# Phase-1 tail: the context transposes move ahead of the query transposes, and the gate projection is split into a context half and a query half

A Trainium2 kernel in raw Bass, reviewed for correctness before it was run.

## The reference

~~~python
import numpy as np
import jax
import jax.numpy as jnp
def _softmax(x, axis=-1):
    return jax.nn.softmax(x, axis=axis)
def _gelu(x):
    return jax.nn.gelu(x, approximate=True)
def _silu(x):
    return jax.nn.silu(x)
def _sigmoid(x):
    return jax.nn.sigmoid(x)
def _layernorm(x, axis=-1, eps=1e-05):
    m = jnp.mean(x, axis=axis, keepdims=True)
    v = jnp.var(x, axis=axis, keepdims=True)
    return (x - m) / jnp.sqrt(v + eps)
def _scatter_add(tgt, idx, src, axis=0):
    return tgt.at[idx].add(src)
def _segment_sum(src, seg, n):
    return jax.ops.segment_sum(src, seg, n)
kernel_name = 'mk_decoder_preln_d1_seqx_r4_4d487b'
def setup_inputs(seed: int=0):
    np.random.seed(seed)
    _w = jnp.asarray
    def _rec_inputs():
        import jax
        import jax.numpy as jnp
        _rk = jax.random.key(seed)
        x = -0.0003929 + 0.9999 * jax.random.normal(jax.random.fold_in(_rk, 1), (8, 256, 256), jnp.float32)
        _lenS = 256 - jax.random.randint(jax.random.fold_in(_rk, 7), (8,), 0, max(1, 256 // 4) + 1, jnp.int32)
        _lenS2 = 256 - jax.random.randint(jax.random.fold_in(_rk, 8), (8,), 0, max(1, 256 // 4) + 1, jnp.int32)
        _ctx_1024P = jax.random.normal(jax.random.fold_in(_rk, 11), (8, 16, 256), jnp.float32)
        _ctx_1024c = jax.random.dirichlet(jax.random.fold_in(_rk, 511), 0.3 * jnp.ones((16,), jnp.float32), (8, 256))
        _ctx_1024t = jnp.einsum('bsk,bkd->bsd', _ctx_1024c, _ctx_1024P)
        _ctx_1024t = _ctx_1024t * jax.lax.rsqrt(jnp.mean(jnp.square(_ctx_1024t)) + 1e-12) * 0.953939
        ctx_1024 = 2.81802e-05 + 1.00001 * (_ctx_1024t + 0.3 * jax.random.normal(jax.random.fold_in(_rk, 611), (8, 256, 256), jnp.float32))
        itok_SxS2_0_2016 = jax.random.randint(jax.random.fold_in(_rk, 12), (256, 256), 0, 2017, jnp.int32)
        return (x, ctx_1024, itok_SxS2_0_2016)
    x, ctx_1024, itok_SxS2_0_2016 = _rec_inputs()
    def _L0_attn_setup():
        import jax, jax.numpy as jnp
        import numpy as np
        H = 16
        key = jax.random.key(seed)
        ks = jax.random.split(key, 7)
        B, L, D, d = (1, 256, 256, 256 // H)
        s = 0.02
        return {'x': jax.random.normal(ks[0], (B, L, D), jnp.float32), 'Wq': jax.random.normal(ks[1], (D, D), jnp.float32) * s, 'Wk': jax.random.normal(ks[2], (D, D), jnp.float32) * s, 'Wv': jax.random.normal(ks[3], (D, D), jnp.float32) * s, 'Wo': jax.random.normal(ks[4], (D, D), jnp.float32) * s, 'gw': jax.random.normal(ks[5], (1, d), jnp.float32) * s, 'sw': jax.random.normal(ks[6], (1, d), jnp.float32) * s}
    _L0_attn_all = _L0_attn_setup()
    _L0_attn_in = {k: v for k, v in _L0_attn_all.items() if k in ('Wq', 'Wk', 'Wv', 'Wo', 'gw', 'sw')}
    del _L0_attn_all
    def _L0_xattn_setup():
        import jax, jax.numpy as jnp
        import numpy as np
        B, S, DIM, NH = (64, 64, 256, 8)
        DH = DIM // NH
        EPS = 1e-06
        LN_EPS = 1e-05
        def _make_hops(n):
            hops = np.zeros((n, n), dtype=np.int64)
            cur = 1
            for i in range(n):
                for j in range(i + 1, n):
                    hops[i, j] = cur
                    hops[j, i] = cur
                    cur += 1
            return (hops, cur)
        def _mlstm_forward(q, k, v, igate_w, igate_b, fgate_w, fgate_b, rpe, ln_w, ln_b, hops):
            Bq, Sq, _ = q.shape
            pos_emb = rpe[hops]
            gate_in = jnp.concatenate([q, k, v], axis=-1)
            ig = gate_in @ igate_w.T + igate_b
            fg = gate_in @ fgate_w.T + fgate_b
            ig = jnp.transpose(ig, (0, 2, 1))
            fg = jnp.transpose(fg, (0, 2, 1))
            qh = q.reshape(Bq, Sq, NH, DH).transpose(0, 2, 1, 3)
            kh = k.reshape(Bq, Sq, NH, DH).transpose(0, 2, 1, 3)
            vh = v.reshape(Bq, Sq, NH, DH).transpose(0, 2, 1, 3)
            log_f = jax.nn.log_sigmoid(fg)
            csum = jnp.cumsum(log_f, axis=-1)
            csum = jnp.concatenate([jnp.zeros((Bq, NH, 1), csum.dtype), csum], axis=-1)
            lfm = csum[:, :, :, None] - csum[:, :, None, :]
            ltr = jnp.tril(jnp.ones((Sq, Sq), dtype=bool))
            log_fg_matrix = jnp.where(ltr, lfm[:, :, 1:, 1:], -jnp.inf)
            log_D = log_fg_matrix + ig[:, :, None, :]
            max_log_D = jnp.max(log_D, axis=-1, keepdims=True)
            D = jnp.exp(log_D - max_log_D)
            k_scaled = kh / np.sqrt(DH).astype(np.float32)
            pe = pos_emb.reshape(Sq, Sq, NH, DH)
            k_hop = jnp.einsum('bhvc,vmhc->bhvm', qh, pe)
            qk = jnp.einsum('bhsd,bhtd->bhst', qh, k_scaled)
            C = (qk + k_hop) * D
            normalizer = jnp.maximum(jnp.abs(jnp.sum(C, axis=-1, keepdims=True)), jnp.exp(-max_log_D))
            Cn = C / (normalizer + EPS)
            h = Cn @ vh
            mu = jnp.mean(h, axis=-1, keepdims=True)
            var = jnp.mean(jnp.square(h - mu), axis=-1, keepdims=True)
            hn = (h - mu) / jnp.sqrt(var + LN_EPS)
            w = (1.0 + ln_w).reshape(NH, DH)
            b = ln_b.reshape(NH, DH)
            hn = hn * w[None, :, None, :] + b[None, :, None, :]
            return hn.transpose(0, 2, 1, 3).reshape(Bq, Sq, DIM)
        key = jax.random.key(seed)
        ks = jax.random.split(key, 8)
        hops_np, curnum = _make_hops(S)
        return {'q': jax.random.normal(ks[0], (B, S, DIM), dtype=jnp.float32), 'k': jax.random.normal(ks[1], (B, S, DIM), dtype=jnp.float32), 'v': jax.random.normal(ks[2], (B, S, DIM), dtype=jnp.float32), 'igate_w': jax.random.normal(ks[3], (NH, 3 * DIM), dtype=jnp.float32) * 0.02, 'igate_b': jax.random.normal(ks[4], (NH,), dtype=jnp.float32) * 0.1, 'fgate_w': jax.random.normal(ks[5], (NH, 3 * DIM), dtype=jnp.float32) * 0.02, 'fgate_b': jnp.linspace(3.0, 6.0, NH, dtype=jnp.float32), 'rpe': jax.random.normal(ks[6], (curnum, DIM), dtype=jnp.float32) * 0.02, 'ln_w': jax.random.normal(ks[7], (DIM,), dtype=jnp.float32) * 0.1, 'ln_b': jnp.zeros((DIM,), dtype=jnp.float32), 'hops': jnp.asarray(hops_np)}
    _L0_xattn_all = _L0_xattn_setup()
    _L0_xattn_in = {k: v for k, v in _L0_xattn_all.items() if k in ('igate_w', 'igate_b', 'fgate_w', 'fgate_b', 'rpe', 'ln_w', 'ln_b')}
    del _L0_xattn_all
    def _L0_ffn_setup():
        import jax, jax.numpy as jnp
        import numpy as np
        B, L, D, I, E, K = (2, 512, 256, 1024, 8, 2)
        LN_EPS = 1e-05
        def _layernorm(x, g, b):
            m = jnp.mean(x, axis=-1, keepdims=True)
            v = jnp.mean(jnp.square(x - m), axis=-1, keepdims=True)
            return (x - m) * jax.lax.rsqrt(v + LN_EPS) * g + b
        key = jax.random.key(seed)
        ks = jax.random.split(key, 4)
        return {'hidden_states': jax.random.normal(ks[0], (B, L, D), dtype=jnp.float32), 'rn_g': jnp.ones((D,), jnp.float32), 'rn_b': jnp.zeros((D,), jnp.float32), 'router_w': jax.random.normal(ks[1], (E, D), jnp.float32) * 0.02, 'router_b': jnp.zeros((E,), jnp.float32), 'ln_g': jnp.ones((E, D), jnp.float32), 'ln_b': jnp.zeros((E, D), jnp.float32), 'w1': jax.random.normal(ks[2], (E, D, I), jnp.float32) * 0.02, 'b1': jnp.zeros((E, I), jnp.float32), 'w2': jax.random.normal(ks[3], (E, I, D), jnp.float32) * 0.02, 'b2': jnp.zeros((E, D), jnp.float32)}
    _L0_ffn_all = _L0_ffn_setup()
    _L0_ffn_in = {k: v for k, v in _L0_ffn_all.items() if k in ('rn_g', 'rn_b', 'router_w', 'router_b', 'ln_g', 'ln_b', 'w1', 'b1', 'w2', 'b2')}
    del _L0_ffn_all
    return {'x': x, 'ctx_1024': ctx_1024, 'itok_SxS2_0_2016': itok_SxS2_0_2016, 'L0_attn_Wq': _L0_attn_in['Wq'], 'L0_attn_Wk': _L0_attn_in['Wk'], 'L0_attn_Wv': _L0_attn_in['Wv'], 'L0_attn_Wo': _L0_attn_in['Wo'], 'L0_attn_gw': _L0_attn_in['gw'], 'L0_attn_sw': _L0_attn_in['sw'], 'L0_xattn_igate_w': _L0_xattn_in['igate_w'], 'L0_xattn_igate_b': _L0_xattn_in['igate_b'], 'L0_xattn_fgate_w': _L0_xattn_in['fgate_w'], 'L0_xattn_fgate_b': _L0_xattn_in['fgate_b'], 'L0_xattn_rpe': _L0_xattn_in['rpe'], 'L0_xattn_ln_w': _L0_xattn_in['ln_w'], 'L0_xattn_ln_b': _L0_xattn_in['ln_b'], 'L0_ffn_rn_g': _L0_ffn_in['rn_g'], 'L0_ffn_rn_b': _L0_ffn_in['rn_b'], 'L0_ffn_router_w': _L0_ffn_in['router_w'], 'L0_ffn_router_b': _L0_ffn_in['router_b'], 'L0_ffn_ln_g': _L0_ffn_in['ln_g'], 'L0_ffn_ln_b': _L0_ffn_in['ln_b'], 'L0_ffn_w1': _L0_ffn_in['w1'], 'L0_ffn_b1': _L0_ffn_in['b1'], 'L0_ffn_w2': _L0_ffn_in['w2'], 'L0_ffn_b2': _L0_ffn_in['b2']}
def reference(x, ctx_1024, itok_SxS2_0_2016, L0_attn_Wq, L0_attn_Wk, L0_attn_Wv, L0_attn_Wo, L0_attn_gw, L0_attn_sw, L0_xattn_igate_w, L0_xattn_igate_b, L0_xattn_fgate_w, L0_xattn_fgate_b, L0_xattn_rpe, L0_xattn_ln_w, L0_xattn_ln_b, L0_ffn_rn_g, L0_ffn_rn_b, L0_ffn_router_w, L0_ffn_router_b, L0_ffn_ln_g, L0_ffn_ln_b, L0_ffn_w1, L0_ffn_b1, L0_ffn_w2, L0_ffn_b2):
    import jax
    import jax.numpy as jnp
    def _L0_attn_ref(x, Wq, Wk, Wv, Wo, gw, sw):
        import jax, jax.numpy as jnp
        import numpy as np
        H = 16
        B, L, D = x.shape
        d = D // H
        Q = (x @ Wq.T).reshape(B, L, H, d)
        K = (x @ Wk.T).reshape(B, L, H, d)
        V = (x @ Wv.T).reshape(B, L, H, d)
        KV = jnp.einsum('blhd,blhe->blhde', K, V)
        g = jax.nn.sigmoid(x.reshape(B, L, H, d) @ gw.T)
        g = jnp.clip(g, 1e-06, None)
        log_c = jnp.clip(jnp.cumsum(jnp.log(g), axis=1), -30.0, 30.0)
        Gc = (jnp.exp(log_c) + 1e-06)[..., None]
        R = jax.nn.silu(K @ sw.T)[..., None]
        S = jnp.cumsum(KV * R / Gc, axis=1) * Gc
        out = jnp.einsum('blhd,blhde->blhe', Q, S).reshape(B, L, D)
        return out @ Wo.T
    def _L0_xattn_ref(q, k, v, igate_w, igate_b, fgate_w, fgate_b, rpe, ln_w, ln_b, hops):
        import jax, jax.numpy as jnp
        import numpy as np
        B, S, DIM, NH = (64, 64, 256, 8)
        DH = DIM // NH
        EPS = 1e-06
        LN_EPS = 1e-05
        def _make_hops(n):
            hops = np.zeros((n, n), dtype=np.int64)
            cur = 1
            for i in range(n):
                for j in range(i + 1, n):
                    hops[i, j] = cur
                    hops[j, i] = cur
                    cur += 1
            return (hops, cur)
        def _mlstm_forward(q, k, v, igate_w, igate_b, fgate_w, fgate_b, rpe, ln_w, ln_b, hops):
            Bq, Sq, _ = q.shape
            pos_emb = rpe[hops]
            gate_in = jnp.concatenate([q, k, v], axis=-1)
            ig = gate_in @ igate_w.T + igate_b
            fg = gate_in @ fgate_w.T + fgate_b
            ig = jnp.transpose(ig, (0, 2, 1))
            fg = jnp.transpose(fg, (0, 2, 1))
            qh = q.reshape(Bq, Sq, NH, DH).transpose(0, 2, 1, 3)
            kh = k.reshape(Bq, Sq, NH, DH).transpose(0, 2, 1, 3)
            vh = v.reshape(Bq, Sq, NH, DH).transpose(0, 2, 1, 3)
            log_f = jax.nn.log_sigmoid(fg)
            csum = jnp.cumsum(log_f, axis=-1)
            csum = jnp.concatenate([jnp.zeros((Bq, NH, 1), csum.dtype), csum], axis=-1)
            lfm = csum[:, :, :, None] - csum[:, :, None, :]
            ltr = jnp.tril(jnp.ones((Sq, Sq), dtype=bool))
            log_fg_matrix = jnp.where(ltr, lfm[:, :, 1:, 1:], -jnp.inf)
            log_D = log_fg_matrix + ig[:, :, None, :]
            max_log_D = jnp.max(log_D, axis=-1, keepdims=True)
            D = jnp.exp(log_D - max_log_D)
            k_scaled = kh / np.sqrt(DH).astype(np.float32)
            pe = pos_emb.reshape(Sq, Sq, NH, DH)
            k_hop = jnp.einsum('bhvc,vmhc->bhvm', qh, pe)
            qk = jnp.einsum('bhsd,bhtd->bhst', qh, k_scaled)
            C = (qk + k_hop) * D
            normalizer = jnp.maximum(jnp.abs(jnp.sum(C, axis=-1, keepdims=True)), jnp.exp(-max_log_D))
            Cn = C / (normalizer + EPS)
            h = Cn @ vh
            mu = jnp.mean(h, axis=-1, keepdims=True)
            var = jnp.mean(jnp.square(h - mu), axis=-1, keepdims=True)
            hn = (h - mu) / jnp.sqrt(var + LN_EPS)
            w = (1.0 + ln_w).reshape(NH, DH)
            b = ln_b.reshape(NH, DH)
            hn = hn * w[None, :, None, :] + b[None, :, None, :]
            return hn.transpose(0, 2, 1, 3).reshape(Bq, Sq, DIM)
        return _mlstm_forward(q, k, v, igate_w, igate_b, fgate_w, fgate_b, rpe, ln_w, ln_b, hops)
    def _L0_ffn_ref(hidden_states, rn_g, rn_b, router_w, router_b, ln_g, ln_b, w1, b1, w2, b2):
        import jax, jax.numpy as jnp
        import numpy as np
        B, L, D, I, E, K = (2, 512, 256, 1024, 8, 2)
        LN_EPS = 1e-05
        def _layernorm(x, g, b):
            m = jnp.mean(x, axis=-1, keepdims=True)
            v = jnp.mean(jnp.square(x - m), axis=-1, keepdims=True)
            return (x - m) * jax.lax.rsqrt(v + LN_EPS) * g + b
        normed = _layernorm(hidden_states, rn_g, rn_b)
        logits = (jnp.einsum('bld,ed->ble', normed, router_w) + router_b).astype(jnp.float32)
        top_w, top_idx = jax.lax.top_k(logits, K)
        top_w = jax.nn.softmax(top_w, axis=-1).astype(hidden_states.dtype)
        onehot = jax.nn.one_hot(top_idx, E, dtype=top_w.dtype)
        combine = jnp.einsum('blke,blk->ble', onehot, top_w)
        out = jnp.zeros_like(hidden_states)
        for e in range(E):
            h = _layernorm(hidden_states, ln_g[e], ln_b[e])
            h = jax.nn.gelu(jnp.einsum('bld,di->bli', h, w1[e]) + b1[e], approximate=False)
            h = jnp.einsum('bli,id->bld', h, w2[e]) + b2[e]
            out = out + combine[..., e:e + 1] * h
        return out
    x = x + _L0_attn_ref(_layernorm(x, axis=-1), L0_attn_Wq, L0_attn_Wk, L0_attn_Wv, L0_attn_Wo, L0_attn_gw, L0_attn_sw)
    x = x + _L0_xattn_ref(_layernorm(x, axis=-1), ctx_1024, ctx_1024, L0_xattn_igate_w, L0_xattn_igate_b, L0_xattn_fgate_w, L0_xattn_fgate_b, L0_xattn_rpe, L0_xattn_ln_w, L0_xattn_ln_b, itok_SxS2_0_2016)
    x = x + _L0_ffn_ref(_layernorm(x, axis=-1), L0_ffn_rn_g, L0_ffn_rn_b, L0_ffn_router_w, L0_ffn_router_b, L0_ffn_ln_g, L0_ffn_ln_b, L0_ffn_w1, L0_ffn_b1, L0_ffn_w2, L0_ffn_b2)
    return x
_drawn_inputs = setup_inputs
def setup_inputs(seed=0):
    import zlib
    import numpy as np
    out = dict(_drawn_inputs(seed))
    spreads = {'L0_xattn_ln_b': (0.0, 0.1),
     'L0_ffn_rn_g': (1.0, 0.2),
     'L0_ffn_rn_b': (0.0, 0.1),
     'L0_ffn_router_b': (0.0, 0.1),
     'L0_ffn_ln_g': (1.0, 0.2),
     'L0_ffn_ln_b': (0.0, 0.1),
     'L0_ffn_b1': (0.0, 0.1),
     'L0_ffn_b2': (0.0, 0.1)}
    factors = {}
    for name, (base, spread) in spreads.items():
        noise = np.random.default_rng([zlib.crc32(name.encode()), seed]).standard_normal(out[name].shape)
        drawn = base * np.exp(spread * noise) if base else spread * noise
        out[name] = jnp.asarray(drawn.astype(out[name].dtype))
    for name, factor in factors.items():
        out[name] = (out[name] * factor).astype(out[name].dtype)
    return out
~~~

## The kernel before

This version passed the check below.

Parts that the change does not touch are left out, as marked.

~~~python
from contextlib import ExitStack
import numpy as np
import concourse.bass as bass
from concourse import mybir
from concourse.bass import ds
F32 = mybir.dt.float32
I32 = mybir.dt.int32
ALU = mybir.AluOpType
ACT = mybir.ActivationFunctionType
AX = mybir.AxisListType.X
P = 128
B, S, D = 8, 256, 256
T = B * S // P
HA, DA = 16, 16
HX, DX = 8, 32
E, I = 8, 1024
KC = D // P
HC = HA // KC
XC = HX // KC
LN_EPS = 1e-5
MLSTM_EPS = 1e-6
C_ID, C_TRI, C_TRIREV, C_ONE, C_BLK = 0, 128, 256, 384, 512
C_HM16, C_HM32, C_IOTA = 640, 648, 652
C_TOK, C_CNT, C_TILE, C_RESET, C_PAD, C_W = 660, 676, 692, 732, 860, 869
NT = 2 * B * S // P + E * (P - 1) // P
ROW = D + 1 + E
NBLK = 257
GRP = 8
NPRE = 64
NRING = 24
NFIRST = 6
NMIX = P // GRP
U_W = 17400
NGS = (NPRE + NRING) // GRP
# ... lines 35 to 68 left out
def build(nc, x_d, ctx_d, ctxr_d, idx_d, cst_d, wqT_d, wkT_d, wvT_d, woT_d, wk_d, gw_d, sw_d, wg_d, gb_d,
          rpe_d, lnw_d, lnb_d, rng_d, rnb_d, rw_d, rb_d, lg_d, lb_d, w1_d, b1_d, w2_d, b2_d, out_d):
    ctx = ExitStack()
    with ctx:
        phase = ExitStack()
        held = []
        def sem(name):
            h = phase.enter_context(nc.semaphore(name))
# ... lines 77 to 92 left out
        def sb(name, shape, dt=F32):
            return ctx.enter_context(nc.sbuf_tensor(name, shape, dt))
# ... lines 95 to 102 left out
        X = sb("X", [P, T, D])
        QT = sb("QT", [P, KC, B, S])
        KH = sb("KH", [P, (NBLK + 1) * HX * B])
        RING = sb("RING", [P, NRING * D])
        U = sb("U", [P, U_W])
        eps_ap = sb("eps", [P, 2])
        pad_v = sb("pad_v", [P, 8])
        PET = sb("PET", [P, 3, 512])
        GT = sb("GT", [P, 2, 2, HX, B])
        hopi = sb("hopi", [P, NBLK], I32)
        EX = sb("EX", [P, 2, HX * B])
        AT = sb("AT", [P, 2, HX * B])
        psum = [ctx.enter_context(nc.psum_tensor(f"ps{k}", [P, 512], F32)) for k in range(8)]
        slots = sb("slots", [P, 2 * T], I32)
        tile_e = sb("tile_e", [P, NT], I32)
        m_dram = nc.dram_tensor("run_max", [HX * B, S], F32).ap()
        rows_dram = nc.dram_tensor("slot_rows", [NT * P, ROW], F32).ap()
# ... lines 120 to 139 left out
        def passes(eng, step):
            with eng.Fori(0, B // 2 - 1) as i:
                step(i, False)
            step(B // 2 - 1, True)
        cu = Carve(U, U_W)
        ce = Carve(PET[:, :, :].rearrange("p a b -> p (a b)"), 3 * 512)
        wqT, wkT, woT = cu(KC, D), cu(KC, D), cu(KC, D)
        wvx = cu(KC, D + 2 * HA)
        wg6 = cu(6, 2 * HX)
        gbias = cu(2 * HX)
        gwc, swc, swb = cu(1), cu(1), cu(HC)
        xna = [ce(2, D) for _ in range(2)]
        xn = [cu(2, D) for _ in range(2)]
        xnT = [cu(KC, S) for _ in range(2)]
        qT = [cu(KC, S) for _ in range(2)]
        kT = [cu(KC, S) for _ in range(2)]
        ktok = [xn[u][:, 0, :] for u in range(2)]
        v2 = [[cu(HA, 2 * DA), cu(HA, 2 * DA)], [cu(HA, 2 * DA), ce(HA, 2 * DA)]]
        vx = [cu(2, D + 2 * HA) for _ in range(2)]
        am = [cu(2, 4, P) for _ in range(2)]
        sm = [cu(KC, P) for _ in range(2)]
        qblk = [cu(2, HC, P) for _ in range(2)]
        gcT = [qblk[u][:, 0, 0:4, :].rearrange("p a b -> p (a b)").rearrange("p (k s) -> p k s", k=KC)
               for u in range(2)]
        lgx = [qblk[u][:, 0, 4:8, :].rearrange("p a b -> p (a b)").rearrange("p (c h e) -> p c h e", c=2, e=DA)
               for u in range(2)]
        cx = [cu(2, D) for _ in range(2)]
        st = [cu(2, 6) for _ in range(2)]
        mv = [cu(2, 2) for _ in range(2)]
        rstd = [cu(2) for _ in range(2)]
        eg = [cu(2, 2 * HA) for _ in range(2)]
        lgg = [cu(2, HA) for _ in range(2)]
        gc = [cu(2, HA) for _ in range(2)]
        coef = [cu(2, HA) for _ in range(2)]
        wkN = qblk[0][:, 0, 0:4, :].rearrange("p a (b c) -> p (a b c)", b=1).rearrange("p (k n) -> p k n", k=KC)
        sp_on = ctx.enter_context(nc.semaphore("sp_on"))
        gat = [ctx.enter_context(nc.semaphore(f"gathered{k}")) for k in range(NGS)]
        ld_idx, ld_cst, ld_x, ld_w = sem("ld_idx"), sem("ld_cst"), sem("ld_x"), sem("ld_w")
        w_ready, w_full = sem("w_ready"), sem("w_full")
        ch_v, ch_a = sem("ch_v"), sem("ch_a")
        mv_r, rstd_r, xn_r = sems("mv_r"), sems("rstd_r"), sems("xn_r")
        mv2_r, rstd2_r, q_r = sems("mv2_r"), sems("rstd2_r"), sems("q_r")
        eg_r, g_r, lg_r, gc_r, vp_r = sems("eg_r"), sems("g_r"), sems("lg_r"), sems("gc_r"), sems("vp_r")
        qb_r, av_d, att_r, cx_r, gct_r, lgx_r = sems("qb_r"), sems("av_d"), sems("att_r"), sems("cx_r"), sems("gct_r"), sems("lgx_r")
        T_full, T_cp, P_full, P_cp = sems("T_full"), sems("T_cp"), sems("P_full"), sems("P_cp")
        S_full, S_cp = sems("S_full"), sems("S_cp")
        TU, PU, SU = 3, 10, 8
        T_XN, T_Q, T_CX = range(TU)
        P_QT, P_KT, P_V0, P_V1, P_KTOK, P_CUM, P_STATE, P_GCT, P_OUT, P_GATE = range(PU)
        def rows_of(n):
            if n < NFIRST or NFIRST + NRING <= n < NPRE + NRING:
                k = n if n < NFIRST else n - NRING
                return KH[:, k * D:(k + 1) * D]
            k = (n - NFIRST if n < NPRE else n - NPRE - NRING) % NRING
            return RING[:, k * D:(k + 1) * D]
        def packed(v):
            return v.rearrange("p (a s) e -> p a (s e)", s=2).rearrange("p a (s e) -> p a s e", e=DA)[:, :, 0:4:3, :]
        def gather(pool, n):
            dst = rows_of(n)
            pool.indirect_dma_start(out=dst, out_offset=None, in_=rpe_d,
                                    in_offset=bass.IndirectOffsetOnAxis(ap=hopi[:, n:n + 1], axis=0)) \
                .then_inc(gat[n // GRP % NGS], 16)
        with nc.Block() as block:
            @block.sync
            def _(sp):
                sp.dma_start(hopi[:, :], idx_d).then_inc(ld_idx, 16)
                prime(sp, T_cp, P_cp, S_cp, att_r)
                sp.dma_start(X[:, 0:4], x_d[0:2].rearrange("b (c p) d -> p (b c) d", p=P)).then_inc(ld_x, 16)
                sp.dma_start(cst[:, :], cst_d).then_inc(ld_cst, 16)
                for dst, src in ((wqT, wqT_d), (wkT, wkT_d), (wvx[:, :, 0:D], wvT_d), (woT, woT_d), (wkN, wk_d)):
                    sp.dma_start(dst, src.rearrange("(k p) n -> p k n", p=P)).then_inc(ld_w, 16)
                sp.dma_start(wg6, wg_d.rearrange("(k p) n -> p k n", p=P)).then_inc(ld_w, 16)
                sp.dma_start(gbias, gb_d.partition_broadcast(P)).then_inc(ld_w, 16)
                sp.dma_start(gwc, gw_d).then_inc(ld_w, 16)
                sp.dma_start(swc, sw_d).then_inc(ld_w, 16)
                sp.dma_start(X[:, 4:T], x_d[2:B].rearrange("b (c p) d -> p (b c) d", p=P)).then_inc(ld_x, 16)
                with sp.Fori(0, B // 2) as i:
                    for u in range(2):
                        sp.wait_ge(T_cp[u], TU * i + 1)
                        sp.sem_inc(sp_on, 1)
                        sp.dma_start(cx[u], ctx_d[ds(2 * i + u, 1)].rearrange("o (c p) d -> p (o c) d", p=P)) \
                            .then_inc(cx_r[u], 16)
            @block.gpsimd
            def _(pool):
# ... lines 224 to 227 left out
            def _(pe):
# ... lines 229 to 231 left out
                for k in range(KC):
                    for o in range(KC):
                        mm = pe.matmul(bank(0, 512)[:, k * HA + o * HC:k * HA + (o + 1) * HC],
                                       wkN[:, o, k * P:(k + 1) * P], swb, start=True, stop=True)
                mm.then_inc(w_full, 1)
                pe.wait_ge(w_ready, 2)
                def turn(dst, src, last_sem):
                    for k in range(KC):
                        for c in range(2):
                            mm = pe.transpose(dst[:, k, c * P:(c + 1) * P], src[:, c, k * P:(k + 1) * P], ident)
                    mm.then_inc(last_sem, 1)
                with pe.Fori(0, B // 2) as i:
                    def t_xn(u):
                        pe.wait_ge(xn_r[u], i + 1)
                        pe.wait_ge(T_cp[u], TU * i + T_XN + 1)
                        turn(bank(4 * u, KC, S), xna[u], T_full[u])
                    def p_feat(u, w, use):
                        pe.wait_ge(T_cp[u], TU * i + T_XN + 1 + 1)
                        pe.wait_ge(P_cp[u], PU * i + use + 1)
                        o = bank(4 * u + 1, KC, S)
                        for j in range(KC):
                            for k in range(KC):
                                mm = pe.matmul(o[:, j, :], w[:, k, j * P:(j + 1) * P], xnT[u][:, k, :],
                                               start=(k == 0), stop=(k == KC - 1))
                        mm.then_inc(P_full[u], 1)
                    def p_tok(u, w, n, c, use):
                        pe.wait_ge(P_cp[u], PU * i + use + 1)
                        for k in range(KC):
                            mm = pe.matmul(bank(4 * u + 1, n), xnT[u][:, k, c * P:(c + 1) * P], w[:, k, 0:n],
                                           start=(k == 0), stop=(k == KC - 1))
                        mm.then_inc(P_full[u], 1)
                    def cum(u):
                        pe.wait_ge(lg_r[u], i + 1)
                        pe.wait_ge(P_cp[u], PU * i + P_CUM + 1)
                        o = bank(4 * u + 1, 2, HA)
                        pe.matmul(o[:, 0, :], tri, lgg[u][:, 0, :], start=True, stop=True)
                        pe.matmul(o[:, 1, :], ones, lgg[u][:, 0, :], start=True, stop=False)
                        pe.matmul(o[:, 1, :], tri, lgg[u][:, 1, :], start=False, stop=True).then_inc(P_full[u], 1)
                    def state(u):
                        pe.wait_ge(vp_r[u], i + 1)
                        pe.wait_ge(P_cp[u], PU * i + P_STATE + 1)
                        o = bank(4 * u + 1, KC, P)
                        for j in range(KC):
                            mm = pe.matmul(o[:, j, :], ktok[u][:, j * P:(j + 1) * P],
                                           packed(v2[u][0])[:, j * XC:(j + 1) * XC],
                                           start=True, stop=True)
                        mm.then_inc(P_full[u], 1)
                    def score(u, n):
                        c, j, half = n // 4, n // 2 % 2, n % 2
                        pe.wait_ge(qb_r[u], 4 * i + n // 2 + 1)
                        if n == 0:
                            pe.wait_ge(P_cp[u], PU * i + P_KT + 1 + 1)
                        pe.wait_ge(S_cp[u], SU * i + n + 1)
                        pe.matmul(bank(4 * u + 2, 512), kT[u][:, j, c * P:(c + 1) * P],
                                  qblk[u][:, n // 2 % 2, half:HC:2, :],
                                  start=True, stop=True).then_inc(S_full[u], 1)
                    def values(u, n):
                        c, j, half = n // 4, n // 2 % 2, n % 2
                        if n == 0:
                            pe.wait_ge(att_r[u], i + 1)
                        o = bank(4 * u + 3, KC, S)[:, j, c * P:(c + 1) * P]
                        if c == 1 and half == 0:
                            if j == 0:
                                pe.wait_ge(P_cp[u], PU * i + P_STATE + 1 + 1)
                            pe.matmul(o, sm[u][:, j, :], qT[u][:, j, P:S], start=True, stop=False, skip_group_check=True)
                        pe.wait_ge(S_cp[u], SU * i + n + 1 + 1)
                        for hh in range(4):
                            mm = pe.matmul(o[32 * hh:32 * hh + 32], v2[u][c][:, j * HC + 2 * hh + half, :],
                                           am[u][:, n % 2, hh, :], start=(c == 0 and half == 0), stop=(half == 1),
                                           skip_group_check=True)
                        mm.then_inc(av_d[u], 1)
                    def gates_feat(u):
                        pe.wait_ge(P_cp[u], PU * i + P_GCT + 1)
                        pe.wait_ge(lgx_r[u], i + 1)
                        o = bank(4 * u + 1, KC, S)
                        for j in range(KC):
                            lx = [lgx[u][:, c, j * HC:(j + 1) * HC].rearrange("p h e -> p (h e)") for c in range(2)]
                            pe.matmul(o[:, j, 0:P], lx[0], tri, start=True, stop=True)
                            pe.matmul(o[:, j, P:S], lx[0], ones, start=True, stop=False)
                            mm = pe.matmul(o[:, j, P:S], lx[1], tri, start=False, stop=True)
                        mm.then_inc(P_full[u], 1)
                    def p_out(u):
                        pe.wait_ge(att_r[u], i + 1 + 1)
                        pe.wait_ge(P_cp[u], PU * i + P_OUT + 1)
                        for c in range(2):
                            for k in range(KC):
                                mm = pe.matmul(bank(4 * u + 1, 2, D)[:, c, :], xnT[u][:, k, c * P:(c + 1) * P],
                                               woT[:, k, :], start=(k == 0), stop=(k == KC - 1))
                        mm.then_inc(P_full[u], 1)
                    def t_q(u):
                        pe.wait_ge(q_r[u], i + 1)
                        pe.wait_ge(T_cp[u], TU * i + T_Q + 1)
                        turn(bank(4 * u, KC, S), xn[u], T_full[u])
                    def t_cx(u):
                        pe.wait_ge(cx_r[u], 16 * i + 16)
                        pe.wait_ge(T_cp[u], TU * i + T_CX + 1)
                        turn(bank(4 * u, KC, S), cx[u], T_full[u])
                    def gates(u):
                        pe.wait_ge(T_cp[u], TU * i + T_CX + 1 + 1)
                        pe.wait_ge(P_cp[u], PU * i + P_GATE + 1)
                        o = bank(4 * u + 1, 2, 2 * HX)
                        for c in range(2):
                            for k in range(4):
                                src = qT[u] if k < 2 else kT[u]
                                mm = pe.matmul(o[:, c, :], src[:, k % 2, c * P:(c + 1) * P], wg6[:, k, :],
                                               start=(k == 0), stop=(k == 3))
                        mm.then_inc(P_full[u], 1)
                    def both(f, *a):
                        for u in range(2):
                            f(u, *a)
                    both(t_xn)
                    both(p_feat, wqT, P_QT)
                    both(p_feat, wkT, P_KT)
                    both(p_tok, wvx, D + 2 * HA, 0, P_V0)
                    both(p_tok, wvx, D + 2 * HA, 1, P_V1)
                    both(p_tok, wkT, D, 0, P_KTOK)
                    both(score, 0)
                    both(cum)
                    both(state)
                    for n in range(1, SU):
                        both(score, n)
                        both(values, n - 1)
                    both(gates_feat)
                    both(values, SU - 1)
                    both(p_out)
                    both(t_q)
                    both(t_cx)
                    both(gates)
            @block.scalar
            def _(act):
                act.preload_act_table_set("natural_log_exp_and_others")
                def rs(i, u, ready, done, link):
                    act.wait_ge(ready[u], i + 1)
                    link(nc.scalar.activation(rstd[u], mv[u][:, :, 1], ACT.Ln, bias=eps_ap[:, 0:1]))
                    nc.scalar.activation(rstd[u], rstd[u], ACT.Exp, scale=-0.5).then_inc(done[u], 1)
                HEAD, CHAIN = 2, 4
                link = Chain(act, ch_a)
                for u in range(2):
                    rs(0, u, mv_r, rstd_r, link)
                def step(i, last):
                    link = Chain(act, ch_a, HEAD + i * CHAIN)
                    def t_copy(u, dsts, use):
                        act.wait_ge(T_full[u], TU * i + use + 1)
                        for dst in dsts:
                            ins = nc.scalar.activation(dst, bank(4 * u, KC, S), ACT.Copy)
                        ins.then_inc(T_cp[u], 1)
                    def p_copy(u, dst, shape, use):
                        act.wait_ge(P_full[u], PU * i + use + 1)
                        nc.scalar.activation(dst, bank(4 * u + 1, *shape), ACT.Copy).then_inc(P_cp[u], 1)
                    for u in range(2):
                        t_copy(u, [xnT[u]], T_XN)
                    for u in range(2):
                        p_copy(u, qT[u], (KC, S), P_QT)
                    for u in range(2):
                        p_copy(u, kT[u], (KC, S), P_KT)
                    for c in range(2):
                        for u in range(2):
                            p_copy(u, vx[u][:, c, :], (D + 2 * HA,), P_V0 + c)
                    for u in range(2):
                        act.wait_ge(P_cp[u], PU * i + P_V1 + 1 + 1)
                        nc.scalar.activation(eg[u], vx[u][:, :, D:D + 2 * HA], ACT.Exp, scale=-1.0).then_inc(eg_r[u], 1)
                    for u in range(2):
                        p_copy(u, ktok[u], (D,), P_KTOK)
                    for u in range(2):
                        act.wait_ge(g_r[u], i + 1)
                        nc.scalar.activation(lgg[u], coef[u], ACT.Ln).then_inc(lg_r[u], 1)
                    for u in range(2):
                        act.wait_ge(P_cp[u], PU * i + P_CUM + 1 + 1)
                        nc.scalar.activation(gc[u], gc[u], ACT.Exp).then_inc(gc_r[u], 1)
                    if not last:
                        for u in range(2):
                            rs(i + 1, u, mv_r, rstd_r, link)
                    for u in range(2):
                        act.wait_ge(S_full[u], SU * i + 6)
                        nc.scalar.activation(lgx[u], lgg[u].unsqueeze(3).to_broadcast([P, 2, HA, DA]), ACT.Copy)                             .then_inc(lgx_r[u], 1)
                    for u in range(2):
                        act.wait_ge(P_cp[u], PU * i + P_GCT + 1 + 1)
                        nc.scalar.activation(gcT[u], gcT[u], ACT.Exp).then_inc(gct_r[u], 1)
                    for u in range(2):
                        rs(i, u, mv2_r, rstd2_r, link)
                    for u in range(2):
                        t_copy(u, [QT[:, :, ds(2 * i + u, 1), :].squeeze(2) if not last else QT[:, :, 2 * i + u, :], qT[u]], T_Q)
                    for u in range(2):
                        t_copy(u, [kT[u]], T_CX)
                    assert last or link.n == CHAIN
                passes(act, step)
            @block.vector
            def _(dve):
                dve.wait_ge(ld_cst, 16)
                dve.wait_ge(ld_w, 16 * 9)
                nc.vector.memset(eps_ap[:, 0:1], LN_EPS)
                nc.vector.memset(eps_ap[:, 1:2], LN_EPS ** 2)
                nc.vector.memset(wvx[:, :, D:D + 2 * HA], 0.0).then_inc(ch_v, 1)
                nc.vector.tensor_scalar(swb, hm16, swc, None, ALU.mult).then_inc(w_ready, 1)
                nc.vector.tensor_tensor(wg6[:, 2:4, :], wg6[:, 2:4, :], wg6[:, 4:6, :], ALU.add)
                dve.wait_ge(ch_v, 1)
                for k in range(KC):
                    nc.vector.tensor_scalar(wvx[:, k, D + k * HC:D + (k + 1) * HC], hm16, gwc, None, ALU.mult)
                dve.wait_ge(w_full, 1)
                nc.vector.tensor_copy(wvx[:, :, D + HA:D + 2 * HA], bank(0, KC, HA)).then_inc(w_ready, 1)
                def spacer():
                    nc.vector.memset(pad_v[:, pads[0] % 8:pads[0] % 8 + 1], 0.0)
                    pads[0] += 1
                pads = [0]
                for u in range(2):
                    for c in range(2):
                        ins = nc.vector.memset(v2[u][c], 0.0)
                def stats(i, u, done, link):
                    t0 = 4 * i + 2 * u
                    spacer()
                    for c in range(2):
                        ins = nc.vector.bn_stats(st[u][:, c, :], X[:, ds(t0 + c, 1)].rearrange("p o d -> p (o d)"))
                    link(ins)
                    spacer()
                    for c in range(2):
                        ins = nc.vector.bn_aggr(mv[u][:, c, :], st[u][:, c, :])
                    ins.then_inc(done[u], 1)
                def norm(i, u, dst, ready, done):
                    dve.wait_ge(ready[u], i + 1)
                    t0 = 4 * i + 2 * u
# ... lines 452 to 462 left out
                HEAD, CHAIN = 3, 16
                def step(i, last):
                    link = Chain(dve, ch_v, HEAD + i * CHAIN)
                    def blocks(u, m):
                        c, j = m // 2, m % 2
                        if m == 0:
                            dve.wait_ge(P_cp[u], PU * i + P_QT + 1 + 1)
                        if m >= 2:
                            dve.wait_ge(S_full[u], SU * i + 2 * (m - 2) + 2)
                        q = qT[u][:, j, c * P:(c + 1) * P].unsqueeze(1).to_broadcast([P, HC, P])
                        nc.vector.tensor_tensor(qblk[u][:, m % 2], q, hm16.unsqueeze(2).to_broadcast([P, HC, P]),
                                                ALU.mult).then_inc(qb_r[u], 1)
# ... lines 475 to 491 left out
                    for u in range(2):
                        dve.wait_ge(P_full[u], PU * i + P_CUM + 1)
                        ins = nc.vector.tensor_scalar(gc[u], bank(4 * u + 1, 2, HA), -30.0, 30.0, ALU.max, ALU.min)
                        ins.then_inc(P_cp[u], 1)
                        dve.wait_ge(lg_r[u], i + 1)
                        link(nc.vector.tensor_tensor(coef[u], vx[u][:, :, D + HA:D + 2 * HA], eg[u][:, :, HA:2 * HA],
# ... lines 498 to 509 left out
                    for n in range(1, SU):
# ... lines 511 to 513 left out
                        for u in range(2):
                            masked(u, n)
                        if n == 3 and not last:
                            for u in range(2):
                                stats(i + 1, u, mv_r, link)
                        if n == 5 and not last:
                            for u in range(2):
                                norm(i + 1, u, xna, rstd_r, xn_r)
                        if n == 1:
                            for u in range(2):
                                dve.wait_ge(P_full[u], PU * i + P_STATE + 1)
                                ins = nc.vector.tensor_tensor(sm[u], bank(4 * u + 1, KC, P),
                                                              blkm.unsqueeze(1).to_broadcast([P, KC, P]), ALU.mult)
                                ins.then_inc(P_cp[u], 1)
                    for u in range(2):
                        dve.wait_ge(P_full[u], PU * i + P_GCT + 1)
                        nc.vector.tensor_scalar(gcT[u], bank(4 * u + 1, KC, S), -30.0, 30.0, ALU.max, ALU.min) \
                            .then_inc(P_cp[u], 1)
                    for u in range(2):
                        dve.wait_ge(gct_r[u], i + 1)
# ... lines 534 to 536 left out
                    for u in range(2):
                        dve.wait_ge(P_full[u], PU * i + P_OUT + 1)
                        xt = X[:, ds(4 * i + 2 * u, 2), :]
                        nc.vector.tensor_tensor(xt, bank(4 * u + 1, 2, D), xt, ALU.add).then_inc(P_cp[u], 1)
                        dve.wait_ge(P_cp[u], PU * i + P_OUT + 1 + 1)
                    for u in range(2):
                        stats(i, u, mv2_r, link)
                    for u in range(2):
                        norm(i, u, xn, rstd2_r, q_r)
                    for u in range(2):
                        dve.wait_ge(P_full[u], PU * i + P_GATE + 1)
                        for c in range(2):
                            o = GT[:, c, :, :, ds(2 * i + u, 1)].rearrange("p g h o -> p (g h) o")
                            ins = nc.vector.tensor_tensor(o, bank(4 * u + 1, 2, 2 * HX)[:, c, :].unsqueeze(2),
                                                          gbias.unsqueeze(2), ALU.add)
                        ins.then_inc(P_cp[u], 1)
                    assert last or link.n == CHAIN, link.n
                passes(dve, step)
        next_phase()
        QBLK = U[:, 0:KC * XC * B * S].rearrange("p (j h b s) -> p j h b s", j=KC, h=XC, b=B)
# ... lines 557 to 560 left out
        NPAIR = (NBLK + 1) // 2
        NGRP = (NBLK + GRP - 1) // GRP
# ... lines 563 to 594 left out
        def copies(copy, wait, e):
            for q in range(NPAIR + 4):
                if q < NPAIR and q % 2 == e:
                    turn_copy(copy, wait, q)
                g = (q - 6) // 4
                if q >= 6 and q % 4 == 2 and g < NGRP - 1 and (1 if g < NMIX else g % 2) == e:
                    group_copy(copy, wait, g)
            if (NGRP - 1) % 2 == e:
                group_copy(copy, wait, NGRP - 1)
        with nc.Block() as block:
# ... lines 605 to 610 left out
            def _(pool):
                for n in range(NPRE + NRING, NBLK):
                    last = n - NRING if n >= NPRE + 2 * NRING else n - NPRE - NRING + NFIRST
                    pool.wait_ge(turned, last // 2 + 1)
                    gather(pool, n)
            @block.tensor
            def _(pe):
                def turn(q):
# ... lines 619 to 624 left out
                    for n in tiles(q):
                        src = rows_of(n)
                        for j in range(KC):
                            mm = pe.transpose(o[:, n % 2, j, :], src[:, j * P:(j + 1) * P], ident)
                    mm.then_inc(turned, 1)
                def products(q):
                    pe.wait_ge(pet_r[q % 2], q // 2 + 1)
                    g = 2 * q // GRP
                    if 2 * q % GRP == 0 and g >= 2:
                        pe.wait_ge(kh_cp[g % 2], g // 2)
                    pet = PET[:, q % 3, :].rearrange("p (n j m) -> p n j m", n=2, j=KC)
                    for n in tiles(q):
                        for j in range(KC):
                            if g < NMIX:
                                o = mixed(g)[n % GRP // 4].rearrange("p n (j h b) s -> p n j h b s", j=KC, h=XC)[:, n % 4, j]
                                if n == 0:
                                    rhs = QBLK[:, j, :, :, S - 1:S].to_broadcast([P, XC, B, 2])
                                else:
                                    rhs = QBLK[:, j, :, :, n - 1:S - n + 1:S - 2 * n]
                            else:
                                o = bank(4 + 2 * (g % 2), GRP, KC, XC, B)[:, n % GRP, j]
                                rhs = QBLK[:, j, :, :, n - 1]
                            mm = pe.matmul(o, pet[:, n % 2, j, :], rhs, start=True, stop=True, skip_group_check=True)
                    mm.then_inc(prod, 1)
                for q in range(NPAIR + 2):
# ... lines 650 to 669 left out
        R = HX * B
# ... lines 671 to 720 left out
        NVX = DX + 1
# ... lines 722 to 739 left out
        AU, BU = 4, 3
        with nc.Block() as block:
# ... lines 742 to 803 left out
            def _(pe):
# ... lines 805 to 812 left out
                def score(i, u, m):
                    j, q, b = m // 3, m % 3, ds(2 * i + u, 1)
                    if m % 2 == 0:
                        pe.wait_ge(A_cp[u], AU * i + m // 2 + 1 + 1)
                    else:
                        pe.wait_ge(A_cp[u], AU * i + 1 + 1)
                        pe.wait_ge(B_cp[u], BU * i + m // 2 + 1)
                    o = bank(4 * u + m % 2, 512)
                    if q < 2:
                        rhs = QBLK[:, j, 2 * q:2 * q + 2, b, :].rearrange("p h o s -> p h (o s)")
                        lhs = mk[u][:, j, 0:P]
                    else:
                        rhs = QBLK[:, j, :, b, P:S].rearrange("p h o s -> p h (o s)")
                        lhs = mk[u][:, j, P:S]
                    pe.matmul(o, lhs, rhs, start=True, stop=True).then_inc((B_full if m % 2 else A_full)[u], 1)
                def values(i, u, j):
                    pe.wait_ge(c_r[j], 3 * (2 * i + u) + 3)
# ... lines 830 to 832 left out
                    for hh in range(XC):
                        h = j * XC + hh
                        for c in range(2):
                            o = bank(4 * u + 2 + c, HX, NVX)[:, h, :]
                            mm = pe.matmul(o, Dm[j][:, hh, c * P:(c + 1) * P], v1[u][:, 0, h, :],
                                           start=True, stop=(c == 0), skip_group_check=True)
                        mm = pe.matmul(o, Dm[j][:, hh, S:S + P], v1[u][:, 1, h, :],
                                       start=False, stop=True, skip_group_check=True)
                    mm.then_inc(pv_r[j], 1)
                keys(0, 0)
# ... lines 843 to 866 left out
            def _(act):
# ... lines 868 to 894 left out
                HEAD, STEP = link.n, 6
# ... lines 896 to 911 left out
            def _(dve):
                def weights(i, u, m):
                    j, q = m // 3, m % 3
                    b = ds(2 * i + u, 1)
                    cpd = (B_cp if m % 2 else A_cp)[u]
                    dve.wait_ge((B_full if m % 2 else A_full)[u], (BU if m % 2 else AU) * i + m // 2 + 3 - 2 * (m % 2))
                    if q < 2:
                        kh = KHv[:, 1:S + 1, j * XC + 2 * q:j * XC + 2 * q + 2, b].rearrange("p s h o -> p h (s o)")
                        n, w, d = 2, S, Dm[j][:, 2 * q:2 * q + 2, 0:S]
                    else:
                        kh = KHv[:, 0:P, j * XC:(j + 1) * XC, b].rearrange("p s h o -> p h (s o)")
                        n, w, d = XC, P, Dm[j][:, :, S:S + P]
# ... lines 924 to 927 left out
                    if q == 2:
                        nc.vector.tensor_tensor(tt[:, :, ::-1], sc[:, :, ::-1], kh, ALU.add).then_inc(cpd, 1)
                    else:
                        nc.vector.tensor_tensor(tt, sc, kh, ALU.add).then_inc(cpd, 1)
                    dve.wait_ge(cpd, (BU if m % 2 else AU) * i + m // 2 + 3 - m % 2)
                    if q == 0:
                        dve.wait_ge(dec_r[j], 2 * i + u + 1)
# ... lines 935 to 969 left out
                STEP = 18
# ... lines 971 to 989 left out
        ZR = RING[:, 0:T * ROW].rearrange("p (t w) -> p t w", w=ROW)
        combT = QT[:, 0, :, :].rearrange("p b s -> p (b s)")
        FS = 4
# ... lines 993 to 1001 left out
        OH = [cl(T, E) for _ in range(2)]
# ... lines 1003 to 1013 left out
        with nc.Block() as block:
# ... lines 1015 to 1040 left out
            def _(pe):
# ... lines 1042 to 1061 left out
                pe.wait_ge(f_pk, 1)
                pe.matmul(bank(0, T * E), tri, picked.rearrange("p t e -> p (t e)"), start=True, stop=True)
                pe.matmul(bank(1, T * E), ones, picked.rearrange("p t e -> p (t e)"), start=True, stop=True).then_inc(f_ps, 1)
                pe.wait_ge(f_cb, 1)
                pe.wait_ge(f_ld, 16)
# ... lines 1067 to 1071 left out
                for t in range(T):
                    mm = pe.matmul(bank(t // 2, 2, D)[:, t % 2], combT[0:E, t * P:(t + 1) * P], b2s[0:E],
                                   start=True, stop=True)
                mm.then_inc(f_bb, 1)
            @block.scalar
# ... lines 1077 to 1094 left out
            def _(dve):
# ... lines 1096 to 1106 left out
                FCHAIN = FS
# ... lines 1108 to 1136 left out
                def wide(a):
                    return a.unsqueeze(2).to_broadcast([P, T, E])
                src = LG
                for k, m in enumerate((M1, M2)):
                    link(nc.vector.tensor_reduce(out=m, in_=src, op=ALU.max, axis=AX))
                    link(nc.vector.tensor_tensor(EQ, src, wide(m), ALU.is_ge))
                    link(nc.vector.tensor_tensor(EQ, EQ, iota, ALU.mult))
                    link(nc.vector.tensor_reduce(out=IX, in_=EQ, op=ALU.min, axis=AX))
                    link(nc.vector.tensor_tensor(OH[k], iota, wide(IX), ALU.is_equal))
                    if k == 0:
                        link(nc.vector.tensor_scalar(LG2, OH[0], -3.0e38, None, ALU.mult))
                        link(nc.vector.tensor_tensor(LG2, LG2, LG, ALU.add))
                        src = LG2
                nc.vector.tensor_tensor(picked, OH[0], OH[1], ALU.add).then_inc(f_pk, 1)
                nc.vector.tensor_tensor(M2, M2, M1, ALU.subtract).then_inc(f_df, 1)
# ... lines 1152 to 1185 left out
        NI = I // P
# ... lines 1187 to 1335 left out
def kernel(**inputs):
# ... lines 1337 to 1340 left out
    arrays = {
# ... lines 1342 to 1344 left out
        "wk": v["L0_attn_Wk"], "gw": np.tile(v["L0_attn_gw"].reshape(DA, 1), (HC, 1)),
        "sw": np.tile(v["L0_attn_sw"].reshape(DA, 1), (HC, 1)), "wg": wg,
# ... lines 1347 to 1357 left out
    args = [nc.dram_tensor(k, a.shape, mybir.dt.from_np(a.dtype), kind="ExternalInput").ap() for k, a in arrays.items()]
    out = nc.dram_tensor("out", (B * S + P, D), F32, kind="ExternalOutput").ap()
# ... lines 1360 to 1362 left out
~~~

## The change

The tail of each batch pair waits on a long chain: output projection, residual add, layer-norm statistics, `norm`, then the query transposes. The context transposes and the part of the gate projection that reads `kT` do not need that chain. The change therefore issues `t_cx` and `gates(u, 0)` while the layer norm is still running. After `t_q`, `gates(u, 1)` adds the query contribution in the same PSUM bank, so less work is left behind the chain.

~~~diff
--- before.py
+++ after.py
@@ -183,9 +183,9 @@
         qb_r, av_d, att_r, cx_r, gct_r, lgx_r = sems("qb_r"), sems("av_d"), sems("att_r"), sems("cx_r"), sems("gct_r"), sems("lgx_r")
         T_full, T_cp, P_full, P_cp = sems("T_full"), sems("T_cp"), sems("P_full"), sems("P_cp")
         S_full, S_cp = sems("S_full"), sems("S_cp")
         TU, PU, SU = 3, 10, 8
-        T_XN, T_Q, T_CX = range(TU)
+        T_XN, T_CX, T_Q = range(TU)
         P_QT, P_KT, P_V0, P_V1, P_KTOK, P_CUM, P_STATE, P_GCT, P_OUT, P_GATE = range(PU)
         def rows_of(n):
             if n < NFIRST or NFIRST + NRING <= n < NPRE + NRING:
                 k = n if n < NFIRST else n - NRING
@@ -325,18 +325,23 @@
                     def t_cx(u):
                         pe.wait_ge(cx_r[u], 16 * i + 16)
                         pe.wait_ge(T_cp[u], TU * i + T_CX + 1)
                         turn(bank(4 * u, KC, S), cx[u], T_full[u])
-                    def gates(u):
-                        pe.wait_ge(T_cp[u], TU * i + T_CX + 1 + 1)
-                        pe.wait_ge(P_cp[u], PU * i + P_GATE + 1)
+                    def gates(u, part):
+                        src = (kT, qT)[part][u]
+                        if part == 0:
+                            pe.wait_ge(T_cp[u], TU * i + T_CX + 1 + 1)
+                            pe.wait_ge(P_cp[u], PU * i + P_GATE + 1)
+                        else:
+                            pe.wait_ge(T_cp[u], TU * i + T_Q + 1 + 1)
                         o = bank(4 * u + 1, 2, 2 * HX)
                         for c in range(2):
-                            for k in range(4):
-                                src = qT[u] if k < 2 else kT[u]
-                                mm = pe.matmul(o[:, c, :], src[:, k % 2, c * P:(c + 1) * P], wg6[:, k, :],
-                                               start=(k == 0), stop=(k == 3))
-                        mm.then_inc(P_full[u], 1)
+                            for k in range(KC):
+                                mm = pe.matmul(o[:, c, :], src[:, k, c * P:(c + 1) * P], wg6[:, 2 * (1 - part) + k, :],
+                                               start=(part == 0 and c == 0 and k == 0), stop=(part == 1 and k == KC - 1),
+                                               skip_group_check=True)
+                        if part == 1:
+                            mm.then_inc(P_full[u], 1)
                     def both(f, *a):
                         for u in range(2):
                             f(u, *a)
                     both(t_xn)
@@ -353,11 +358,12 @@
                         both(values, n - 1)
                     both(gates_feat)
                     both(values, SU - 1)
                     both(p_out)
+                    both(t_cx)
+                    both(gates, 0)
                     both(t_q)
-                    both(t_cx)
-                    both(gates)
+                    both(gates, 1)
             @block.scalar
             def _(act):
                 act.preload_act_table_set("natural_log_exp_and_others")
                 def rs(i, u, ready, done, link):
@@ -407,13 +413,13 @@
                     for u in range(2):
                         act.wait_ge(P_cp[u], PU * i + P_GCT + 1 + 1)
                         nc.scalar.activation(gcT[u], gcT[u], ACT.Exp).then_inc(gct_r[u], 1)
                     for u in range(2):
+                        t_copy(u, [kT[u]], T_CX)
+                    for u in range(2):
                         rs(i, u, mv2_r, rstd2_r, link)
                     for u in range(2):
                         t_copy(u, [QT[:, :, ds(2 * i + u, 1), :].squeeze(2) if not last else QT[:, :, 2 * i + u, :], qT[u]], T_Q)
-                    for u in range(2):
-                        t_copy(u, [kT[u]], T_CX)
                     assert last or link.n == CHAIN
                 passes(act, step)
             @block.vector
             def _(dve):
~~~

## The check

The check is the build for the chip, then a run in the instruction-level simulator with its race detector on. The run must end, and the outputs must be finite and agree with the reference within bounds. The ways it can end:

A. it passes
B. a data race: two accesses to the same memory (SBUF, PSUM or DRAM) that nothing orders, a PSUM bank conflict among them
C. a semaphore race: a wait that different increments can meet, or an increment or clear that is not ordered with a wait and can change what the wait sees
D. deadlock or hang: instructions wait on each other for ever, whether the build finds the cycle, the simulator stops, or the run times out
E. NaN or inf turns up in an output or on the way
F. wrong values: finite, but they differ from the reference by more than the check allows
G. a read of memory that was never written or still holds another tile's data, or an access out of bounds
H. the build refuses the kernel: no space, an operand or instruction that the hardware rules do not allow, or a check of the builder such as low-precision accumulation
I. the chip stops the program with an error

## The review, before the run

**Gate accumulation in bank `4u+1`.** This is the part that deserves the least trust. Each group now stays open across `t_q`, and two column ranges (c = 0 and c = 1, 16 columns each) share the bank.
- Only the first matmul has `start=(part == 0 and c == 0 and k == 0)`. The Trainium skill's PSUM page says that such a matmul clears the written-bits of its whole 2 KiB bank, over the quadrants it writes, and leaves the data.
- The output covers 128 partitions, so all four quadrants are cleared. The first c = 1 matmul finds clear bits and overwrites the stale `p_out` result. The later matmuls add.
- A second start at c = 1 would have cleared the bits of c = 0, and part 1 would then have overwritten the context half. The code avoids this.
- Between the parts PE issues only `t_q`, into `bank(4 * u, ...)`, and the other unit's gates, into the other unit's bank. Nothing else starts a group in bank `4u+1`.
- `skip_group_check=True` is set on the matmuls of both groups. `values` already uses that flag.
- The remaining risk is a simulator that clears only the 16 addressed columns. In that case c = 1 would add to stale data.

**Bank `4u+1` against DVE.** Part 0 waits for `P_cp >= 10i + 10`. With one priming increment, that means nine copies this trip, the residual read of P_OUT included. `P_full` rises once, after part 1, so it still rises ten times per trip. DVE's wait for `10i + 10` therefore means both halves are done. The next trip's P_QT waits for `10i + 11`, after DVE's gate read.

**`T_cp` and `T_full`, with T_XN, T_CX, T_Q = 0, 1, 2.**
- `t_cx` waits for `T_cp >= 3i + 2` (XN copied). Part 0 waits for `3i + 3` (`kT` copied).
- `t_q` waits for `3i + 3`, so bank `4u` has been emptied. Part 1 waits for `3i + 4` (`qT` copied).
- The next `t_xn` also waits for `3i + 4`.
- ACT waits for `T_full` at `3i + 1`, `3i + 2` and `3i + 3`, in the same order in which PE issues the transposes. Counts agree on all four trips, because the peeled last `step` uses the same formula.

**`kT` overwritten earlier.** The ACT copy waits for `T_full` from `t_cx`. PE issues `t_cx` after all eight scores and after both `p_out` calls, so every score read has completed. Part 0 reads `kT` after the copy. The next trip's P_KT copy waits for a later PE increment.

**`qT`.** It is still rewritten only at T_Q, after the scores and the state matmul. Its last reader, part 1, precedes the next P_QT result in PE order.

**`cx` reuse.** SP reloads after `T_cp >= 3i + 1`. That count now ends with the previous trip's T_Q copy, which comes after its T_CX copy. The old transposes have therefore finished reading `cx`.

**Deadlock.**
- ACT's new wait on `t_cx` comes after both `gct_r` exponentials. `p_out` needs `att_r`, which DVE can produce once those have run. PE then reaches `t_cx` without the layer norm.
- Part 0 needs the `kT` copies and DVE's residual add. Neither depends on `t_q`.
- ACT then runs `rs(mv2_r)`, DVE runs `norm`, and `q_r` releases `t_q`. No edge goes back.

**Chains.** The moved `t_copy` makes no `link` call, so ACT still has four links per full step.

**Shapes and weights.** `2 * (1 - part) + k` selects `wg6[2:4]` for `kT` and `wg6[0:2]` for `qT`, the same pairing as before. DVE has already added the value weights into `wg6[2:4]`.

**Numerics.** Only the order of an fp32 sum of four products changes. A routing flip would need a near tie at rounding level.

**Unseen lines.** `norm` and `masked` are partly hidden. A use of T_Q or T_CX there would follow the renumbering, and PE issues `t_cx` without waiting for `norm`.

Chances: A 91%, B 2%, C 1%, D 1%, E 0.5%, F 3%, G 0.5%, H 1%, I 0%.

Forecast: A

## The result

The version passed the check.

## An earlier try

An earlier version of this change gave wrong values:

~~~text
output 0 (8, 256, 256): relative error 1.166e-01 (under 2e-2 is asked for); farthest at (3, 10, 52): -0.8306304812431335 for 1.7046771049499512
~~~

From that version to this one:

~~~diff
--- before.py
+++ after.py
@@ -331,19 +331,19 @@
                         if part == 0:
                             pe.wait_ge(T_cp[u], TU * i + T_CX + 1 + 1)
                             pe.wait_ge(P_cp[u], PU * i + P_GATE + 1)
                         else:
                             pe.wait_ge(T_cp[u], TU * i + T_Q + 1 + 1)
                         o = bank(4 * u + 1, 2, 2 * HX)
                         for c in range(2):
                             for k in range(KC):
                                 mm = pe.matmul(o[:, c, :], src[:, k, c * P:(c + 1) * P], wg6[:, 2 * (1 - part) + k, :],
-                                               start=(part == 0 and k == 0), stop=(part == 1 and k == KC - 1),
+                                               start=(part == 0 and c == 0 and k == 0), stop=(part == 1 and k == KC - 1),
                                                skip_group_check=True)
                         if part == 1:
                             mm.then_inc(P_full[u], 1)
                     def both(f, *a):
                         for u in range(2):
                             f(u, *a)
                     both(t_xn)
                     both(p_feat, wqT, P_QT)
                     both(p_feat, wkT, P_KT)
~~~

## Which parts matter

Each of these was run through the same check:

- the change without its part at lines 187 to 187 (from `T_XN, T_Q, T_CX = range(TU)`) of the kernel before: deadlocked ("DeadlockException: Deadlock detected! / simulate(): machine quiescent with 20 timeline(s) still parked — deadlock: /   core 0 I-1280: parked on SemWait { wait: SyncWait { sync_type: semaphore, id: 128, ant_name: Some("rstd2_r0"), wait_mode: sem_ge_reg, wait_value: None, wait_reg: Some("DVE_tmp_1003") }, receive_overhead_ns: 7 }")

## Why

The riskiest place is the gate accumulation in `bank(4 * u + 1, 2, 2 * HX)`, where two 16-column groups stay open across `t_q`. The line that keeps the numbers right is `start=(part == 0 and c == 0 and k == 0)`. That single start clears the written-bits of the whole bank in all four quadrants, since the output has 128 partitions. The first c = 1 matmul therefore finds clear bits and overwrites what `p_out` left there. Every later matmul adds.

The earlier try decides this point. As printed, it differed only in `start=(part == 0 and k == 0)`, which starts a second time at c = 1. That start clears the bits of c = 0, whose context products are already in PSUM. In part 1 the first c = 0 matmul then overwrites the context half, and the next one adds to the query half alone. Gates for tokens 0 to 127 of each batch lose their key and value terms. The run gave a relative error of 1.166e-01. Its farthest element, (3, 10, 52), is at position 10, inside that half; this agrees with the explanation but would not prove it alone.

The same try closes the doubt left in the review. Had the simulator cleared only the 16 addressed columns, a start for each group would have been right. It was wrong, so the clear reaches further.

The second risky place is the numbering `T_XN, T_CX, T_Q = range(TU)`. These indices set the counts on `T_cp` and `T_full`, so they must follow issue order.
- On PE the order is `t_xn`, then `p_out`, `t_cx`, `gates(u, 0)`, `t_q`.
- On ACT it is the T_XN copy, later the `kT` copy, then `rs(i, u, mv2_r, rstd2_r, link)`, then the T_Q copy.

With the old numbering T_CX is 2, so on the first trip `t_cx` waits for `T_cp >= 3`. By then `T_cp` holds 2: one priming increment, as the wait formulas imply, and the XN copy. The next increment would come from ACT's `kT` copy, which waits for `T_full >= 3`. Only `t_xn` has raised `T_full`, so it holds 1. PE waits for ACT and ACT waits for PE. The `rs` behind that copy never runs, so DVE's `norm` waits for ever on `rstd2_r`. The tool message names exactly this wait, on `rstd2_r0`. The PE and ACT halves of the cycle are counted from the code; the printed message does not show them.

Among the changed lines, two carry the ordering between engines on the bank.
- Part 0 waits `pe.wait_ge(P_cp[u], PU * i + P_GATE + 1)`, that is 10i + 10, which includes DVE's residual read of P_OUT. Without it, PE could write the bank while DVE reads it (not run).
- `if part == 1:` before the increment keeps DVE from reading a half sum and keeps `P_full` at ten per trip. An increment after each part would break both (not run).

The T_CX copy overwrites `kT` after `T_full` from `t_cx`, which PE issues after every score of the trip. Part 1 reads `qT` after `T_cp >= 3i + 4`.

The weight index `2 * (1 - part) + k` keeps `kT` with rows 2:4 and `qT` with 0:2. The passing values agree with that.

The evidence does not settle whether the reordering saves time, nor whether each of the other waits is needed, since none was removed in a run.

## On a chip

No chip run is shown. The Trainium skill's PSUM page reports the same rule measured on trn2 (a start clears the written-bits of the whole bank over the written quadrants, and a clear bit means overwrite), so the single-start idiom should carry over. It also says that a mistake of this kind raises no error on the chip, so a comparison with a reference is still needed there.

## The review in hindsight

The forecast was right, and the deciding step was the bank analysis: "A second start at c = 1 would have cleared the bits of c = 0, and part 1 would then have overwritten the context half." That is the fault which the failing earlier try had and this version does not.

The review kept 3% for wrong values; the remaining risk it named for this bank was a simulator that clears only the addressed columns. The code alone could not close that; the earlier try's failure does.

The counts for `T_cp` and `T_full` were also right: waits of `3i + 2`, `3i + 3` and `3i + 4` on PE, matched by `3i + 1` to `3i + 3` on ACT "in the same order in which PE issues the transposes". The run without the renumbering shows that this agreement carries the change. The review checked the counts but did not say that the old numbering would lock PE and ACT at `t_cx`; its deadlock section treats only dependencies between stages.

## What to carry to other kernels

When a PSUM accumulation is split so that several groups in one bank stay open together, put the start flag only on the first matmul in that bank and quadrant, and check that the groups use disjoint columns. A start on a second group in the same quadrants clears its open neighbour's written-bits, and the neighbour's next matmul then overwrites its partial sum. When stages that share a counting semaphore are reordered, renumber their indices to the new issue order and recount the first trip on both engines; a stale index can make each side wait for an increment that the other has not reached.
